# Expert block loop: row transposes batched in sets of four, with a deeper up-projection and hidden-activation pipeline

A Trainium2 kernel in raw Bass, reviewed for correctness before it was run.

## The reference

~~~python
import numpy as np
import jax
import jax.numpy as jnp
def _softmax(x, axis=-1):
    return jax.nn.softmax(x, axis=axis)
def _gelu(x):
    return jax.nn.gelu(x, approximate=True)
def _silu(x):
    return jax.nn.silu(x)
def _sigmoid(x):
    return jax.nn.sigmoid(x)
def _layernorm(x, axis=-1, eps=1e-05):
    m = jnp.mean(x, axis=axis, keepdims=True)
    v = jnp.var(x, axis=axis, keepdims=True)
    return (x - m) / jnp.sqrt(v + eps)
def _scatter_add(tgt, idx, src, axis=0):
    return tgt.at[idx].add(src)
def _segment_sum(src, seg, n):
    return jax.ops.segment_sum(src, seg, n)
kernel_name = 'mk_flamingo_gated_d1_seqx_r8_c4bdaf'
def setup_inputs(seed: int=0):
    np.random.seed(seed)
    _w = jnp.asarray
    def _rec_inputs():
        import jax
        import jax.numpy as jnp
        _rk = jax.random.key(seed)
        x = -0.0003929 + 0.9999 * jax.random.normal(jax.random.fold_in(_rk, 1), (64, 64, 128), jnp.float32)
        _lenS = 64 - jax.random.randint(jax.random.fold_in(_rk, 7), (64,), 0, max(1, 64 // 4) + 1, jnp.int32)
        _lenS2 = 64 - jax.random.randint(jax.random.fold_in(_rk, 8), (64,), 0, max(1, 64 // 4) + 1, jnp.int32)
        _ctx_1024P = jax.random.normal(jax.random.fold_in(_rk, 11), (64, 16, 128), jnp.float32)
        _ctx_1024c = jax.random.dirichlet(jax.random.fold_in(_rk, 511), 0.3 * jnp.ones((16,), jnp.float32), (64, 64))
        _ctx_1024t = jnp.einsum('bsk,bkd->bsd', _ctx_1024c, _ctx_1024P)
        _ctx_1024t = _ctx_1024t * jax.lax.rsqrt(jnp.mean(jnp.square(_ctx_1024t)) + 1e-12) * 0.953939
        ctx_1024 = 2.81802e-05 + 1.00001 * (_ctx_1024t + 0.3 * jax.random.normal(jax.random.fold_in(_rk, 611), (64, 64, 128), jnp.float32))
        _g = jax.random.normal(jax.random.fold_in(_rk, 9001), (2, 1), jnp.float32)
        _g = jnp.sign(_g) * jnp.maximum(jnp.abs(_g), 1.0) + (_g == 0) * 1.0
        g_xattn = _g[0]
        g_ffn = _g[1]
        return (x, ctx_1024, g_xattn, g_ffn)
    x, ctx_1024, g_xattn, g_ffn = _rec_inputs()
    def _L0_xattn_setup():
        import jax, jax.numpy as jnp
        import numpy as np
        B, L, D = (4, 512, 128)
        key = jax.random.key(seed)
        k1, k2 = jax.random.split(key)
        Q = jax.random.normal(k1, (B, L, D), dtype=jnp.float32)
        K = jax.random.normal(k2, (B, L, D), dtype=jnp.float32)
        return {'Q': Q, 'K': K}
    _L0_xattn_all = _L0_xattn_setup()
    _L0_xattn_in = {k: v for k, v in _L0_xattn_all.items() if k in ()}
    del _L0_xattn_all
    def _L0_ffn_setup():
        import jax, jax.numpy as jnp
        import numpy as np
        D_MODEL = 128
        N_EXPERTS = 8
        TOP_K = 2
        HIDDEN = 4 * D_MODEL
        key = jax.random.key(seed)
        ks = jax.random.split(key, 6)
        B, S = (2, 256)
        x = jax.random.normal(ks[0], (B, S, D_MODEL), dtype=jnp.float32)
        shared_w1 = jax.random.normal(ks[1], (HIDDEN, D_MODEL), dtype=jnp.float32) * 0.02
        shared_w2 = jax.random.normal(ks[2], (D_MODEL, HIDDEN), dtype=jnp.float32) * 0.02
        experts_w1 = jax.random.normal(ks[3], (N_EXPERTS, HIDDEN, D_MODEL), dtype=jnp.float32) * 0.02
        experts_w2 = jax.random.normal(ks[4], (N_EXPERTS, D_MODEL, HIDDEN), dtype=jnp.float32) * 0.02
        gate_w = jax.random.normal(ks[5], (N_EXPERTS, D_MODEL), dtype=jnp.float32) * 0.02
        return {'x': x, 'shared_w1': shared_w1, 'shared_w2': shared_w2, 'experts_w1': experts_w1, 'experts_w2': experts_w2, 'gate_w': gate_w}
    _L0_ffn_all = _L0_ffn_setup()
    _L0_ffn_in = {k: v for k, v in _L0_ffn_all.items() if k in ('shared_w1', 'shared_w2', 'experts_w1', 'experts_w2', 'gate_w')}
    del _L0_ffn_all
    return {'x': x, 'ctx_1024': ctx_1024, 'g_xattn': g_xattn, 'g_ffn': g_ffn, 'L0_ffn_shared_w1': _L0_ffn_in['shared_w1'], 'L0_ffn_shared_w2': _L0_ffn_in['shared_w2'], 'L0_ffn_experts_w1': _L0_ffn_in['experts_w1'], 'L0_ffn_experts_w2': _L0_ffn_in['experts_w2'], 'L0_ffn_gate_w': _L0_ffn_in['gate_w']}
def reference(x, ctx_1024, g_xattn, g_ffn, L0_ffn_shared_w1, L0_ffn_shared_w2, L0_ffn_experts_w1, L0_ffn_experts_w2, L0_ffn_gate_w):
    import jax
    import jax.numpy as jnp
    def _L0_xattn_ref(Q, K):
        import jax, jax.numpy as jnp
        import numpy as np
        B, L, D = (4, 512, 128)
        scores = jnp.einsum('btd,bsd->bts', K, K)
        Lq = Q.shape[1]
        mask = jnp.tril(jnp.ones((Lq, Lq), dtype=scores.dtype))
        scores = scores * mask[None, :, :]
        Q_proj = jnp.einsum('bts,bsd->btd', scores, Q)
        return Q + Q_proj
    def _L0_ffn_ref(x, shared_w1, shared_w2, experts_w1, experts_w2, gate_w):
        import jax, jax.numpy as jnp
        import numpy as np
        D_MODEL = 128
        N_EXPERTS = 8
        TOP_K = 2
        HIDDEN = 4 * D_MODEL
        B, S, D = x.shape
        T = B * S
        x_flat = x.reshape(T, D)
        shared = jnp.einsum('td,dh->th', x_flat, shared_w1.T)
        shared = jnp.einsum('th,hd->td', jax.nn.silu(shared), shared_w2.T)
        gate_logits = x_flat @ gate_w.T
        top_k_gates, top_k_idx = jax.lax.top_k(gate_logits, TOP_K)
        top_k_gates = jax.nn.softmax(top_k_gates, axis=1)
        gates = jnp.zeros((T, N_EXPERTS), dtype=x.dtype)
        gates = gates.at[jnp.arange(T)[:, None], top_k_idx].set(top_k_gates)
        h = jnp.einsum('td,ehd->teh', x_flat, experts_w1)
        expert_out = jnp.einsum('teh,edh->ted', jax.nn.silu(h), experts_w2)
        selected = jnp.einsum('ted,te->td', expert_out, gates)
        return (shared + selected).reshape(B, S, D)
    x = x + jnp.tanh(g_xattn[0]) * _L0_xattn_ref(_layernorm(x, axis=-1), ctx_1024)
    x = x + jnp.tanh(g_ffn[0]) * _L0_ffn_ref(_layernorm(x, axis=-1), L0_ffn_shared_w1, L0_ffn_shared_w2, L0_ffn_experts_w1, L0_ffn_experts_w2, L0_ffn_gate_w)
    return x
_drawn_inputs = setup_inputs
def setup_inputs(seed=0):
    import zlib
    import numpy as np
    out = dict(_drawn_inputs(seed))
    spreads = {}
    factors = {'L0_ffn_shared_w1': 24.876,
     'L0_ffn_shared_w2': 21.879,
     'L0_ffn_experts_w1': 32.011,
     'L0_ffn_experts_w2': 28.559,
     'L0_ffn_gate_w': 32.069}
    for name, (base, spread) in spreads.items():
        noise = np.random.default_rng([zlib.crc32(name.encode()), seed]).standard_normal(out[name].shape)
        drawn = base * np.exp(spread * noise) if base else spread * noise
        out[name] = jnp.asarray(drawn.astype(out[name].dtype))
    for name, factor in factors.items():
        out[name] = (out[name] * factor).astype(out[name].dtype)
    return out
~~~

## The kernel before

This version passed the check below.

~~~python
import concourse.bass as bass
from concourse import mybir
from contextlib import ExitStack
def flamingo_gated_moe(nc, xP, ctxT, g_xattn, g_ffn, sw1T, sw2T, w1T, w2T, gateT, outP):
    f32 = mybir.dt.float32
    bf16 = mybir.dt.bfloat16
    i32 = mybir.dt.int32
    ALU = mybir.AluOpType
    ACT = mybir.ActivationFunctionType
    AX = mybir.AxisListType.X
    ds = bass.ds
    P = 128
    S = 64
    D = 128
    T = xP.shape[1]
    H = sw1T.shape[1]
    E = gateT.shape[1]
    K = 2
    TILES = T // P
    HC = H // P
    G = 4
    GROUPS = TILES // G
    GW = G * D
    EPS = 1e-5
    USED = (K * T + E * (P - 1)) // P
    BLOCKS = -(-USED // 8) * 8
    P_SHIFT = P.bit_length() - 1
    FAR = -3.0e38
    PAIRS = 16
    PARTS = K * TILES // PAIRS
    CHOICES = K * TILES
    X_RING = 24
    W_RING = 6
    Y_RING = 8
    Y_SLOTS = 4
    LOADS = ((0, 1), (1, 2), (2, 4), (4, 6), (6, 8))
    load_of = [next(i for i, (a, b) in enumerate(LOADS) if a <= g < b) for g in range(GROUPS)]
    stack = ExitStack()
    with stack:
        def sb(name, shape, dt=f32):
            return stack.enter_context(nc.sbuf_tensor(name, shape, dt))
        def sem(name):
            return stack.enter_context(nc.semaphore(name))
        n_dram = nc.dram_tensor("n_rows", (T, D), f32, kind="Internal").ap()
        y_dram = nc.dram_tensor("y_rows", (K * T + BLOCKS * P, D), f32, kind="Internal").ap()
        n_rows = n_dram.rearrange("(p t) d -> p (t d)", p=P)
        y_by_choice = y_dram[0:K * T, :].rearrange("(p k t) d -> p k (t d)", p=P, k=K)
        xres = sb("xres", [P, T])
        kT = sb("kT", [D, T])
        nT = sb("nT", [D, T])
        n = sb("n", [P, T])
        sw1 = sb("sw1", [D, H])
        sw2 = sb("sw2", [P, HC * D])
        w2 = sb("w2", [P, E * HC * D])
        w1_ring = sb("w1_ring", [D, W_RING, H])
        gT = sb("gT", [D, E])
        ident = sb("ident", [P, P])
        mask = sb("mask", [P, P])
        ident4 = sb("ident4", [P, G, P], bf16)
        before = sb("before", [P, P], bf16)
        ones = sb("ones", [P, P], bf16)
        lane_row = sb("lane_row", [P, P], bf16)
        block_row = sb("block_row", [P, BLOCKS], bf16)
        choice_row = sb("choice_row", [P, CHOICES], bf16)
        block_start = sb("block_start", [1, BLOCKS])
        lane = sb("lane", [P, 1])
        pad_row = sb("pad_row", [P, BLOCKS])
        rev_expert = sb("rev_expert", [P, E])
        tanh_g = sb("tanh_g", [P, 2])
        stats = sb("stats", [P, 2, 2, G, 6])
        mv1 = sb("mv1", [P, GROUPS, G, 2])
        rstd1 = sb("rstd1", [P, GROUPS, G])
        mv2 = sb("mv2", [P, GROUPS, G, 2])
        rstd2 = sb("rstd2", [P, GROUPS, G])
        shift2 = sb("shift2", [P, GROUPS, G])
        neg_mean = sb("neg_mean", [P, GROUPS, G])
        minus_half = sb("minus_half", [P, G])
        unused = sb("unused", [P, 3])
        q = sb("q", [P, 2, GW])
        scores = sb("scores", [P, 2, GW])
        sT = sb("sT", [P, 2, HC, GW])
        cells = E * TILES
        def by_tile(name):
            return sb(name, [P, TILES, E])
        def by_expert(name):
            return sb(name, [P, E, TILES])
        logit, work, work2 = by_tile("logit"), by_tile("work"), by_tile("work2")
        pick = [by_tile("pick0"), by_tile("pick1")]
        total, upto, where, restart = by_expert("total"), by_expert("upto"), by_expert("where"), by_expert("restart")
        best = sb("best", [P, K, TILES])
        rank = sb("rank", [P, TILES])
        picked = sb("picked", [P, TILES, E], bf16)
        count_i = sb("count_i", [P, E], i32)
        padded = sb("padded", [P, E])
        upto_e = sb("upto_e", [P, E])
        ones_e = sb("ones_e", [P, E])
        start_e = sb("start_e", [P, E])
        passed = sb("passed", [1, BLOCKS, E])
        expert_f = sb("expert_f", [1, BLOCKS])
        weight_at = sb("weight_at", [1, BLOCKS], i32)
        slot = sb("slot", [P, K, TILES])
        slot_i = sb("slot_i", [P, CHOICES], i32)
        slot_lane_i = sb("slot_lane_i", [P, CHOICES], i32)
        slot_block_i = sb("slot_block_i", [P, CHOICES], i32)
        slot_lane = sb("slot_lane", [P, CHOICES], bf16)
        slot_block = sb("slot_block", [P, CHOICES], bf16)
        gate_e = sb("gate_e", [P, TILES])
        gate_d = sb("gate_d", [P, TILES])
        gates = sb("gates", [P, K, TILES])
        at_lane = kT[:, :].bitcast(bf16).rearrange("p (i d) -> p i d", d=P)
        at_block = sb("at_block", [P, CHOICES, 2 * BLOCKS], bf16)
        inverse = sb("inverse", [P, 2 * BLOCKS])
        is_pad = sb("is_pad", [P, BLOCKS])
        dest_f = sb("dest_f", [P, BLOCKS])
        tile_f = sb("tile_f", [P, BLOCKS])
        source_f = sb("source_f", [P, BLOCKS])
        dest = sb("dest", [P, BLOCKS], i32)
        source = sb("source", [P, BLOCKS], i32)
        x_ring = sb("x_ring", [P, X_RING, D])
        xT = sb("xT", [D, 2, P])
        hT = sb("hT", [P, 2, H])
        y = sb("y", [P, Y_RING, D])
        y_in = n[:, 0:Y_SLOTS * K * GW].rearrange("p (j k d) -> p j k d", j=Y_SLOTS, k=K)
        bank = [stack.enter_context(nc.psum_tensor(f"bank{i}", [P, 512], f32)) for i in range(8)]
        ps_s, ps_q, ps_n, ps_logit = bank[0], bank[1], bank[2], bank[3]
        ps_sup, ps_so = [bank[4], bank[5], bank[6]], [bank[7], bank[0]]
        ps_before, ps_total, ps_inverse = bank[1][:, 0:cells], bank[1][:, cells:2 * cells], bank[2]
        ps_x, ps_up, ps_y = [bank[3], bank[1]], [bank[4], bank[5]], [bank[6], bank[7]]
        consts_ready = sem("consts_ready")
        pool_steps = sem("pool_steps")
        small_in = sem("small_in")
        x_in = [sem(f"x_in{i}") for i in range(len(LOADS))]
        ctx_in = [sem(f"ctx_in{i}") for i in range(len(LOADS))]
        sw_in = sem("sw_in")
        w2_in = sem("w2_in")
        tanh_done = sem("tanh_done")
        s_psum = sem("s_psum")
        scores_done = sem("scores_done")
        stats1_part = sem("stats1_part")
        stats1_done = sem("stats1_done")
        rstd1_part = sem("rstd1_part")
        rstd1_done = sem("rstd1_done")
        q_done = sem("q_done")
        attn_psum = sem("attn_psum")
        x1_done = sem("x1_done")
        stats2_part = sem("stats2_part")
        stats2_done = sem("stats2_done")
        scale2_part = sem("scale2_part")
        scale2_done = sem("scale2_done")
        n_done = sem("n_done")
        n_stored = sem("n_stored")
        nT_psum = sem("nT_psum")
        nT_done = sem("nT_done")
        logit_psum = sem("logit_psum")
        route = sem("route")
        gate_gap_done = sem("gate_gap_done")
        gate_exp = sem("gate_exp")
        gates_done = sem("gates_done")
        picked_done = sem("picked_done")
        prefix_psum = sem("prefix_psum")
        prefix_read = sem("prefix_read")
        weight_at_done = sem("weight_at_done")
        onehot_part = sem("onehot_part")
        onehot_done = sem("onehot_done")
        inverse_psum = sem("inverse_psum")
        tables_done = sem("tables_done")
        sup_psum = sem("sup_psum")
        sT_done = sem("sT_done")
        sdown_done = sem("sdown_done")
        shared_done = sem("shared_done")
        gathered = [sem(f"gathered{j}") for j in range(X_RING)]
        scattered = [sem(f"scattered{j}") for j in range(Y_RING)]
        w1_in = [sem(f"w1_in{j}") for j in range(W_RING)]
        xT_psum = sem("xT_psum")
        xT_done = sem("xT_done")
        up_psum = sem("up_psum")
        hT_done = sem("hT_done")
        y_psum = sem("y_psum")
        y_done = sem("y_done")
        y_loaded = [sem(f"y_loaded{j}") for j in range(Y_SLOTS)]
        scaled_done = sem("scaled_done")
        half_done = sem("half_done")
        out_done = sem("out_done")
        stored = sem("stored")
        def at_least(eng, semaphore, value):
            if value > 0:
                eng.wait_ge(semaphore, value)
        def group(g):
            return slice(g * GW, (g + 1) * GW)
        def tile(g, t):
            return slice(g * GW + t * D, g * GW + (t + 1) * D)
        def steps_of(*stages):
            for step in range(GROUPS + max(lag for lag, _ in stages)):
                for lag, stage in stages:
                    if 0 <= step - lag < GROUPS:
                        stage(step - lag)
        block = stack.enter_context(nc.Block())
        @block.sync
        def _(sp):
            def load(i):
                a, b = LOADS[i][0] * GW, LOADS[i][1] * GW
                sp.dma_start(kT[:, a:b], ctxT[:, a:b]).then_inc(ctx_in[i], 16)
                sp.dma_start(xres[:, a:b], xP[:, a:b]).then_inc(x_in[i], 16)
            load(0)
            load(1)
            sp.dma_start(tanh_g[:, 0:1], g_xattn.rearrange("(a n) -> a n", a=1).to_broadcast([P, 1])).then_inc(small_in, 16)
            sp.dma_start(tanh_g[:, 1:2], g_ffn.rearrange("(a n) -> a n", a=1).to_broadcast([P, 1])).then_inc(small_in, 16)
            sp.dma_start(gT[:, :], gateT).then_inc(small_in, 16)
            for i in range(2, len(LOADS)):
                load(i)
            sp.dma_start(sw1[:, :], sw1T).then_inc(sw_in, 16)
            sp.dma_start(sw2[:, :], sw2T).then_inc(sw_in, 16)
            for g in range(GROUPS):
                sp.wait_ge(n_done, G * (g + 1))
                sp.dma_start(n_rows[:, group(g)], n[:, group(g)]).then_inc(n_stored, 16)
            for half in range(2):
                cols = slice(half * E * H // 2, (half + 1) * E * H // 2)
                sp.dma_start(w2[:, cols], w2T[:, cols]).then_inc(w2_in, 16)
            sp.wait_ge(weight_at_done, 1)
            weight_reg = [sp.alloc_register(f"sp_weight{i}") for i in range(2)]
            def load_w1(b):
                slot_w = b % W_RING
                reg = weight_reg[b % 2]
                sp.reg_load(reg, weight_at[0:1, b:b + 1])
                at = sp.snap(reg, min_val=0, max_val=(E - 1) * H)
                at_least(sp, up_psum, b - W_RING + 1)
                sp.dma_start(w1_ring[:, slot_w], w1T[:, ds(at, H)]).then_inc(w1_in[slot_w], 16)
            for b in range(USED):
                load_w1(b)
            for j in range(Y_RING):
                sp.wait_ge(scattered[j], 16 * len(range(j, USED, Y_RING)))
            def load_y(g):
                j = g % Y_SLOTS
                at_least(sp, out_done, g - Y_SLOTS + 1)
                for k in range(K):
                    sp.dma_start(y_in[:, j, k], y_by_choice[:, k, group(g)]).then_inc(y_loaded[j], 16)
            def store_out(g):
                sp.wait_ge(out_done, g + 1)
                sp.dma_start(outP[:, group(g)], xres[:, group(g)]).then_inc(stored, 16)
            for g in range(Y_SLOTS):
                load_y(g)
            for g in range(GROUPS):
                if g + Y_SLOTS < GROUPS:
                    load_y(g + Y_SLOTS)
                store_out(g)
            sp.wait_ge(stored, 16 * GROUPS)
        @block.gpsimd
        def _(pool):
            step = [0]
            def chained(instruction):
                step[0] += 1
                instruction.then_inc(pool_steps, 1)
                pool.wait_ge(pool_steps, step[0])
            chained(pool.memset(ident[:, :], 0.0))
            chained(pool.affine_select(out=ident[:, :], in_=ident[:, :], compare_op=ALU.not_equal, fill=1.0,
                                       base=0, pattern=[[-1, P]], channel_multiplier=1))
            chained(pool.memset(ident4[:, :, :], 0.0))
            chained(pool.affine_select(out=ident4[:, :, :], in_=ident4[:, :, :], compare_op=ALU.not_equal, fill=1.0,
                                       base=0, pattern=[[0, G], [-1, P]], channel_multiplier=1))
            chained(pool.memset(mask[:, :], 1.0))
            chained(pool.affine_select(out=mask[:, :], in_=mask[:, :], compare_op=ALU.is_ge, fill=0.0,
                                       base=0, pattern=[[1, P]], channel_multiplier=-1))
            chained(pool.affine_select(out=mask[:, S:P], in_=mask[:, S:P], compare_op=ALU.is_ge, fill=0.0,
                                       base=-S, pattern=[[0, P - S]], channel_multiplier=1))
            chained(pool.memset(minus_half[:, :], -0.5))
            pool.memset(unused[:, 1:2], 0.0).then_inc(consts_ready, 1)
            def scale1(g):
                pool.wait_ge(stats1_done, g + 1)
                pool.tensor_scalar(rstd1[:, g], mv1[:, g, :, 1], EPS, None, ALU.add).then_inc(rstd1_part, 1)
                pool.wait_ge(rstd1_part, g + 1)
                pool.tensor_tensor(rstd1[:, g], rstd1[:, g], minus_half[:, :], ALU.pow).then_inc(rstd1_done, 1)
            def scale2(g):
                pool.wait_ge(stats2_done, g + 1)
                pool.tensor_scalar(rstd2[:, g], mv2[:, g, :, 1], EPS, None, ALU.add).then_inc(scale2_part, 1)
                pool.tensor_scalar(neg_mean[:, g], mv2[:, g, :, 0], -1.0, None, ALU.mult).then_inc(scale2_part, 1)
                pool.wait_ge(scale2_part, 3 * g + 2)
                pool.tensor_tensor(rstd2[:, g], rstd2[:, g], minus_half[:, :], ALU.pow).then_inc(scale2_part, 1)
                pool.wait_ge(scale2_part, 3 * g + 3)
                pool.tensor_tensor(shift2[:, g], neg_mean[:, g], rstd2[:, g], ALU.mult).then_inc(scale2_done, 1)
            steps_of((0, scale1), (2, scale2))
            chained(pool.memset(before[:, :], 1.0))
            chained(pool.affine_select(out=before[:, :], in_=before[:, :], compare_op=ALU.is_gt, fill=0.0,
                                       base=0, pattern=[[1, P]], channel_multiplier=-1))
            chained(pool.memset(ones[:, :], 1.0))
            chained(pool.memset(ones_e[:, :], 1.0))
            chained(pool.iota(rev_expert[:, :], pattern=[[-1, E]], base=E, channel_multiplier=0,
                              allow_small_or_imprecise_dtypes=True))
            chained(pool.iota(block_start[:, :], pattern=[[P, BLOCKS]], base=0, channel_multiplier=0,
                              allow_small_or_imprecise_dtypes=True))
            chained(pool.iota(lane_row[:, :], pattern=[[1, P]], base=0, channel_multiplier=0,
                              allow_small_or_imprecise_dtypes=True))
            chained(pool.iota(block_row[:, :], pattern=[[1, BLOCKS]], base=0, channel_multiplier=0,
                              allow_small_or_imprecise_dtypes=True))
            chained(pool.iota(choice_row[:, :], pattern=[[1, CHOICES]], base=1, channel_multiplier=0,
                              allow_small_or_imprecise_dtypes=True))
            chained(pool.iota(lane[:, :], pattern=[[0, 1]], base=0, channel_multiplier=1,
                              allow_small_or_imprecise_dtypes=True))
            chained(pool.iota(pad_row[:, :], pattern=[[P, BLOCKS]], base=K * T + 1, channel_multiplier=1,
                              allow_small_or_imprecise_dtypes=True))
            pool.memset(unused[:, 2:3], 0.0).then_inc(consts_ready, 1)
            def gather(b):
                j = b % X_RING
                at_least(pool, xT_psum, b - X_RING + 1)
                pool.indirect_dma_start(out=x_ring[:, j], out_offset=None, in_=n_dram[:, :],
                                        in_offset=bass.IndirectOffsetOnAxis(ap=source[:, b:b + 1], axis=0))\
                    .then_inc(gathered[j], 16)
            def scatter(b):
                j = b % Y_RING
                pool.wait_ge(y_done, b + 1)
                pool.indirect_dma_start(out=y_dram[:, :],
                                        out_offset=bass.IndirectOffsetOnAxis(ap=dest[:, b:b + 1], axis=0),
                                        in_=y[:, j], in_offset=None).then_inc(scattered[j], 16)
            pool.wait_ge(tables_done, 1)
            pool.wait_ge(n_stored, 16 * GROUPS)
            for b in range(X_RING):
                gather(b)
            for b in range(USED):
                scatter(b)
                if b + X_RING < USED:
                    gather(b + X_RING)
            def add_second(g):
                pool.wait_ge(scaled_done, G * (g + 1))
                pool.wait_ge(half_done, G * (g + 1))
                pool.tensor_tensor(xres[:, group(g)], xres[:, group(g)], y_in[:, g % Y_SLOTS, 1], ALU.add)\
                    .then_inc(out_done, 1)
            for g in range(GROUPS):
                add_second(g)
        @block.scalar
        def _(act):
            act.preload_act_table(ACT.Silu)
            act.wait_ge(small_in, 48)
            act.activation(tanh_g[:, :], tanh_g[:, :], ACT.Tanh).then_inc(tanh_done, 1)
            def normalise(g):
                act.wait_ge(scale2_done, g + 1)
                for t in range(G):
                    act.activation(n[:, tile(g, t)], xres[:, tile(g, t)], ACT.Identity,
                                   bias=shift2[:, g, t:t + 1], scale=rstd2[:, g, t:t + 1]).then_inc(n_done, 1)
            def evacuate_nT(g):
                act.wait_ge(nT_psum, g + 1)
                act.activation(nT[:, group(g)], ps_n[:, :], ACT.Copy).then_inc(nT_done, 1)
            steps_of((4, evacuate_nT), (3, normalise))
            def shared_silu(s):
                for c in range(HC):
                    i = HC * s + c
                    act.wait_ge(sup_psum, i + 1)
                    at_least(act, sdown_done, s - 1)
                    act.activation(sT[:, s % 2, c], ps_sup[i % 3][:, :], ACT.Silu).then_inc(sT_done, 1)
            for s in range(GROUPS):
                shared_silu(s)
            act.wait_ge(gate_gap_done, 1)
            act.activation(gate_e[:, :], gate_d[:, :], ACT.Exp).then_inc(gate_exp, 1)
            act.preload_act_table(ACT.Silu)
            def silu(b):
                act.wait_ge(up_psum, b + 1)
                at_least(act, y_psum, b - 1)
                act.activation(hT[:, b % 2], ps_up[b % 2][:, :], ACT.Silu).then_inc(hT_done, 1)
            def evacuate_y(b):
                act.wait_ge(y_psum, b + 1)
                at_least(act, scattered[b % Y_RING], 16 * (b // Y_RING))
                act.activation(y[:, b % Y_RING], ps_y[b % 2][:, 0:D], ACT.Copy).then_inc(y_done, 1)
            silu(0)
            for b in range(USED):
                if b + 1 < USED:
                    silu(b + 1)
                evacuate_y(b)
            def scale_second(g):
                j = g % Y_SLOTS
                act.wait_ge(y_loaded[j], 16 * K * (g // Y_SLOTS + 1))
                for t in range(G):
                    cols = slice(t * D, (t + 1) * D)
                    act.activation(y_in[:, j, 1, cols], y_in[:, j, 1, cols], ACT.Copy,
                                   scale=gates[:, 1, g * G + t:g * G + t + 1]).then_inc(scaled_done, 1)
            act.wait_ge(gates_done, 1)
            for g in range(GROUPS):
                scale_second(g)
        @block.vector
        def _(dve):
            step = [0]
            def chained(instruction):
                step[0] += 1
                instruction.then_inc(route, 1)
                dve.wait_ge(route, step[0])
            def mean_variance(g, mv, which, part):
                for t in range(G):
                    dve.bn_stats(stats[:, which, g % 2, t, :], xres[:, tile(g, t)]).then_inc(part, 1)
                dve.wait_ge(part, G * (g + 1))
                for t in range(G):
                    last = dve.bn_aggr(mv[:, g, t, :], stats[:, which, g % 2, t, :])
                return last
            def statistics(g):
                dve.wait_ge(x_in[load_of[g]], 16)
                mean_variance(g, mv1, 0, stats1_part).then_inc(stats1_done, 1)
            def centre_and_scale(g):
                dve.wait_ge(rstd1_done, g + 1)
                at_least(dve, attn_psum, g - 1)
                for t in range(G):
                    last = dve.tensor_scalar(q[:, g % 2, t * D:(t + 1) * D], xres[:, tile(g, t)], mv1[:, g, t, 0:1],
                                             rstd1[:, g, t:t + 1], ALU.subtract, ALU.mult)
                last.then_inc(q_done, 1)
            def mask_scores(g):
                if g == 0:
                    dve.wait_ge(consts_ready, 1)
                at_least(dve, attn_psum, g - 1)
                dve.wait_ge(s_psum, g + 1)
                dve.tensor_tensor(scores[:, g % 2].rearrange("p (t d) -> p t d", d=P),
                                  ps_s[:, :].rearrange("p (t d) -> p t d", d=P),
                                  mask[:, :].unsqueeze(1).to_broadcast([P, G, P]), ALU.mult).then_inc(scores_done, 1)
            def residual(g):
                if g == 0:
                    dve.wait_ge(tanh_done, 1)
                dve.wait_ge(attn_psum, g + 1)
                dve.scalar_tensor_tensor(out=xres[:, group(g)], in0=ps_q[:, :], scalar=tanh_g[:, 0:1],
                                         in1=xres[:, group(g)], op0=ALU.mult, op1=ALU.add).then_inc(x1_done, 1)
                dve.wait_ge(x1_done, g + 1)
                mean_variance(g, mv2, 1, stats2_part).then_inc(stats2_done, 1)
            steps_of((0, statistics), (1, mask_scores), (1, centre_and_scale), (2, residual))
            def add_shared(s):
                dve.wait_ge(sdown_done, s + 1)
                dve.scalar_tensor_tensor(out=xres[:, group(s)], in0=ps_so[s % 2][:, :], scalar=tanh_g[:, 1:2],
                                         in1=xres[:, group(s)], op0=ALU.mult, op1=ALU.add).then_inc(shared_done, 1)
            dve.wait_ge(logit_psum, GROUPS)
            dve.wait_ge(consts_ready, 2)
            chained(dve.memset(restart[:, :, :], 1.0))
            chained(dve.memset(restart[:, :, 0:1], 0.0))
            chained(dve.tensor_copy(logit[:, :, :], ps_logit[:, 0:cells].rearrange("p (t e) -> p t e", e=E)))
            rev = rev_expert[:, :].unsqueeze(1).to_broadcast([P, TILES, E])
            left = logit
            for k in range(K):
                top = best[:, k].unsqueeze(2)
                chained(dve.tensor_reduce(best[:, k], left[:, :, :], AX, ALU.max))
                chained(dve.tensor_tensor(work[:, :, :], left[:, :, :], top.to_broadcast([P, TILES, E]), ALU.is_equal))
                chained(dve.tensor_tensor(work[:, :, :], work[:, :, :], rev, ALU.mult))
                chained(dve.tensor_reduce(rank[:, :], work[:, :, :], AX, ALU.max))
                chained(dve.tensor_tensor(pick[k][:, :, :], rank[:, :].unsqueeze(2).to_broadcast([P, TILES, E]), rev,
                                          ALU.is_equal))
                if k == 0:
                    chained(dve.scalar_tensor_tensor(out=work2[:, :, :], in0=pick[0][:, :, :], scalar=FAR,
                                                     in1=logit[:, :, :], op0=ALU.mult, op1=ALU.add))
                    left = work2
            dve.tensor_tensor(picked[:, :, :], pick[0][:, :, :], pick[1][:, :, :], ALU.add).then_inc(picked_done, 1)
            dve.tensor_tensor(gate_d[:, :], best[:, 1], best[:, 0], ALU.subtract).then_inc(gate_gap_done, 1)
            dve.wait_ge(prefix_psum, 1)
            expert_tile = "p (e t) -> p e t"
            chained(dve.tensor_copy(total[:, :, :], ps_total.rearrange(expert_tile, t=TILES)))
            chained(dve.tensor_tensor_scan(upto[:, :, :].rearrange("p e t -> p (e t)"),
                                           restart[:, :, :].rearrange("p e t -> p (e t)"),
                                           total[:, :, :].rearrange("p e t -> p (e t)"), 0.0, ALU.mult, ALU.add))
            chained(dve.tensor_scalar(count_i[:, :], upto[:, :, TILES - 1], float(P - 1), None, ALU.add))
            chained(dve.tensor_scalar(count_i[:, :], count_i[:, :], P_SHIFT, P_SHIFT, ALU.logical_shift_right,
                                      ALU.logical_shift_left))
            chained(dve.tensor_copy(padded[:, :], count_i[:, :]))
            chained(dve.tensor_tensor_scan(upto_e[:, :], ones_e[:, :], padded[:, :], 0.0, ALU.mult, ALU.add))
            chained(dve.tensor_tensor(start_e[:, :], upto_e[:, :], padded[:, :], ALU.subtract))
            add_shared(0)
            chained(dve.tensor_tensor(where[:, :, :], upto[:, :, :], total[:, :, :], ALU.subtract))
            chained(dve.tensor_tensor(where[:, :, :], where[:, :, :],
                                      start_e[:, :].unsqueeze(2).to_broadcast([P, E, TILES]), ALU.add))
            chained(dve.tensor_tensor(where[:, :, :], where[:, :, :],
                                      ps_before.rearrange(expert_tile, t=TILES), ALU.add))
            for k in range(K):
                chained(dve.tensor_tensor(work[:, :, :], where[:, :, :].rearrange("p e t -> p t e"), pick[k][:, :, :],
                                          ALU.mult))
                chained(dve.tensor_reduce(slot[:, k], work[:, :, :], AX, ALU.add))
            chained(dve.tensor_copy(slot_i[:, :], slot[:, :, :].rearrange("p k t -> p (k t)")))
            chained(dve.tensor_scalar(slot_lane_i[:, :], slot_i[:, :], P - 1, None, ALU.bitwise_and))
            chained(dve.tensor_scalar(slot_block_i[:, :], slot_i[:, :], P_SHIFT, None, ALU.logical_shift_right))
            chained(dve.tensor_copy(slot_lane[:, :], slot_lane_i[:, :]))
            chained(dve.tensor_copy(slot_block[:, :], slot_block_i[:, :]))
            add_shared(1)
            for part in range(PARTS):
                some = slice(part * PAIRS, (part + 1) * PAIRS)
                dve.tensor_tensor(at_lane[:, some], lane_row[:, :].unsqueeze(1).to_broadcast([P, PAIRS, P]),
                                  slot_lane[:, some].unsqueeze(2).to_broadcast([P, PAIRS, P]), ALU.is_equal)
                dve.tensor_tensor(at_block[:, some, 0:BLOCKS], block_row[:, :].unsqueeze(1).to_broadcast([P, PAIRS, BLOCKS]),
                                  slot_block[:, some].unsqueeze(2).to_broadcast([P, PAIRS, BLOCKS]), ALU.is_equal)\
                    .then_inc(onehot_part, 1)
                dve.wait_ge(onehot_part, 2 * part + 1)
                dve.tensor_scalar(at_block[:, some, BLOCKS:], at_block[:, some, 0:BLOCKS], lane[:, 0:1], None, ALU.mult)\
                    .then_inc(onehot_part, 1)
                dve.wait_ge(onehot_part, 2 * part + 2)
                dve.tensor_tensor(at_block[:, some, 0:BLOCKS], at_block[:, some, 0:BLOCKS],
                                  choice_row[:, some].unsqueeze(2).to_broadcast([P, PAIRS, BLOCKS]), ALU.mult)\
                    .then_inc(onehot_done, 1)
                add_shared(2 + part)
            chained(dve.tensor_tensor(passed[:, :, :], upto_e[0:1, :].unsqueeze(1).to_broadcast([1, BLOCKS, E]),
                                      block_start[:, :].unsqueeze(2).to_broadcast([1, BLOCKS, E]), ALU.is_le))
            chained(dve.tensor_reduce(expert_f[:, :], passed[:, :, :], AX, ALU.add))
            dve.tensor_scalar(weight_at[:, :], expert_f[:, :], float(E - 1), float(H), ALU.min, ALU.mult)\
                .then_inc(weight_at_done, 1)
            dve.wait_ge(inverse_psum, 1)
            chained(dve.tensor_copy(inverse[:, :], ps_inverse[:, 0:2 * BLOCKS]))
            choice, token_lane = inverse[:, 0:BLOCKS], inverse[:, BLOCKS:]
            chained(dve.tensor_scalar(tile_f[:, :], choice, float(TILES) + 0.5, -float(TILES), ALU.is_gt, ALU.mult))
            chained(dve.tensor_tensor(tile_f[:, :], tile_f[:, :], choice, ALU.add))
            chained(dve.scalar_tensor_tensor(out=source_f[:, :], in0=token_lane, scalar=float(TILES),
                                             in1=tile_f[:, :], op0=ALU.mult, op1=ALU.add))
            chained(dve.tensor_scalar(source[:, :], source_f[:, :], -1.0, 0.0, ALU.add, ALU.max))
            chained(dve.scalar_tensor_tensor(out=dest_f[:, :], in0=token_lane, scalar=float(CHOICES),
                                             in1=choice, op0=ALU.mult, op1=ALU.add))
            chained(dve.scalar_tensor_tensor(out=is_pad[:, :], in0=choice, scalar=0.0, in1=pad_row[:, :],
                                             op0=ALU.is_equal, op1=ALU.mult))
            dve.scalar_tensor_tensor(out=dest[:, :], in0=dest_f[:, :], scalar=-1.0, in1=is_pad[:, :],
                                     op0=ALU.add, op1=ALU.add).then_inc(tables_done, 1)
            for s in range(2 + PARTS, GROUPS):
                add_shared(s)
            def evacuate_xT(b):
                dve.wait_ge(xT_psum, b + 1)
                at_least(dve, up_psum, b - 1)
                dve.tensor_copy(xT[:, b % 2], ps_x[b % 2][:, 0:P]).then_inc(xT_done, 1)
            for b in range(USED):
                evacuate_xT(b)
            dve.wait_ge(gate_exp, 1)
            chained(dve.tensor_scalar(gate_d[:, :], gate_e[:, :], 1.0, None, ALU.add))
            chained(dve.reciprocal(gates[:, 0], gate_d[:, :]))
            chained(dve.tensor_tensor(gates[:, 1], gates[:, 0], gate_e[:, :], ALU.mult))
            dve.tensor_scalar(gates[:, :, :], gates[:, :, :], tanh_g[:, 1:2], None, ALU.mult).then_inc(gates_done, 1)
            dve.wait_ge(gates_done, 1)
            def combine(g):
                j = g % Y_SLOTS
                dve.wait_ge(y_loaded[j], 16 * K * (g // Y_SLOTS + 1))
                for t in range(G):
                    dve.scalar_tensor_tensor(out=xres[:, tile(g, t)], in0=y_in[:, j, 0, t * D:(t + 1) * D],
                                             scalar=gates[:, 0, g * G + t:g * G + t + 1], in1=xres[:, tile(g, t)],
                                             op0=ALU.mult, op1=ALU.add).then_inc(half_done, 1)
            for g in range(GROUPS):
                combine(g)
        @block.tensor
        def _(pe):
            def score(g):
                pe.wait_ge(ctx_in[load_of[g]], 16)
                if g == 0:
                    pe.wait_ge(consts_ready, 1)
                at_least(pe, scores_done, g)
                pe.matmul(ps_s[:, :], ident4[:, 0], ident4[:, :, :].rearrange("p t d -> p (t d)"), start=True, stop=False,
                          skip_group_check=True)
                for t in range(G):
                    k_t = kT[:, tile(g, t)]
                    last = pe.matmul(ps_s[:, t * P:(t + 1) * P], k_t, k_t, start=False, stop=(t == G - 1),
                                     skip_group_check=True)
                last.then_inc(s_psum, 1)
            def apply_scores(g):
                pe.wait_ge(scores_done, g + 1)
                pe.wait_ge(q_done, g + 1)
                at_least(pe, x1_done, g)
                for t in range(G):
                    cols = slice(t * P, (t + 1) * P)
                    last = pe.matmul(ps_q[:, cols], scores[:, g % 2, cols], q[:, g % 2, cols], start=True, stop=True)
                last.then_inc(attn_psum, 1)
            def transpose_n(g):
                pe.wait_ge(n_done, G * (g + 1))
                at_least(pe, nT_done, g)
                for t in range(G):
                    last = pe.transpose(ps_n[:, t * P:(t + 1) * P], n[:, tile(g, t)], ident[:, :])
                last.then_inc(nT_psum, 1)
            def logits(g):
                if g == 0:
                    pe.wait_ge(small_in, 48)
                pe.wait_ge(nT_done, g + 1)
                for t in range(G):
                    i = g * G + t
                    last = pe.matmul(ps_logit[:, i * E:(i + 1) * E], nT[:, tile(g, t)], gT[:, :], start=True, stop=True)
                last.then_inc(logit_psum, 1)
            steps_of((2, apply_scores), (0, score), (4, transpose_n), (5, logits))
            def shared_up(s):
                if s == 0:
                    pe.wait_ge(sw_in, 32)
                    pe.wait_ge(scores_done, GROUPS)
                for c in range(HC):
                    i = HC * s + c
                    at_least(pe, sT_done, i - 2)
                    pe.matmul(ps_sup[i % 3][:, :], sw1[:, c * P:(c + 1) * P], nT[:, group(s)],
                              start=True, stop=True).then_inc(sup_psum, 1)
            def shared_down(s):
                pe.wait_ge(sT_done, HC * (s + 1))
                at_least(pe, shared_done, s - 1)
                for t in range(G):
                    cols = slice(t * P, (t + 1) * P)
                    for c in range(HC):
                        last = pe.matmul(ps_so[s % 2][:, cols], sT[:, s % 2, c, cols], sw2[:, c * D:(c + 1) * D],
                                         start=(c == 0), stop=(c == HC - 1))
                last.then_inc(sdown_done, 1)
            def prefix_counts():
                pe.wait_ge(picked_done, 1)
                counted = picked[:, :, :].rearrange("p t e -> p e t")
                pe.matmul(ps_before.rearrange("p (e t) -> p e t", e=E), before[:, :], counted, start=True, stop=True)
                pe.matmul(ps_total.rearrange("p (e t) -> p e t", e=E), ones[:, :], counted, start=True, stop=True)\
                    .then_inc(prefix_psum, 1)
            def invert(part):
                pe.wait_ge(onehot_done, part + 1)
                for i in range(part * PAIRS, (part + 1) * PAIRS):
                    last = pe.matmul(ps_inverse[:, 0:2 * BLOCKS], at_lane[:, i], at_block[:, i], start=(i == 0),
                                     stop=(i == CHOICES - 1))
                if part == PARTS - 1:
                    last.then_inc(inverse_psum, 1)
            shared_up(0)
            for s in range(GROUPS):
                if s + 1 < GROUPS:
                    shared_up(s + 1)
                shared_down(s)
                if s == 1:
                    prefix_counts()
                if s >= 4:
                    invert(s - 4)
            def transpose_rows(b):
                j = b % X_RING
                pe.wait_ge(gathered[j], 16 * (b // X_RING + 1))
                at_least(pe, xT_done, b - 1)
                pe.transpose(ps_x[b % 2][:, 0:P], x_ring[:, j], ident[:, :]).then_inc(xT_psum, 1)
            weight_reg = [pe.alloc_register(f"pe_weight{i}") for i in range(4)]
            def set_weights(b):
                pe.reg_load(weight_reg[b % 4], weight_at[0:1, b:b + 1])
            def up(b):
                pe.wait_ge(xT_done, b + 1)
                pe.wait_ge(w1_in[b % W_RING], 16 * (b // W_RING + 1))
                at_least(pe, hT_done, b - 1)
                for c in range(HC):
                    cols = slice(c * P, (c + 1) * P)
                    last = pe.matmul(ps_up[b % 2][:, cols], w1_ring[:, b % W_RING, cols], xT[:, b % 2],
                                     start=True, stop=True)
                last.then_inc(up_psum, 1)
            def down(b):
                at = pe.snap(weight_reg[b % 4], min_val=0, max_val=(E - 1) * H)
                pe.wait_ge(hT_done, b + 1)
                at_least(pe, y_done, b - 1)
                for c in range(HC):
                    last = pe.matmul(ps_y[b % 2][:, 0:D], hT[:, b % 2, c * P:(c + 1) * P], w2[:, ds(at + c * D, D)],
                                     start=(c == 0), stop=(c == HC - 1))
                last.then_inc(y_psum, 1)
            pe.wait_ge(w2_in, 32)
            pe.wait_ge(weight_at_done, 1)
            pe.wait_ge(tables_done, 1)
            pe.wait_ge(shared_done, GROUPS)
            set_weights(0)
            set_weights(1)
            transpose_rows(0)
            transpose_rows(1)
            up(0)
            for b in range(USED):
                if b + 2 < USED:
                    transpose_rows(b + 2)
                    set_weights(b + 2)
                if b + 1 < USED:
                    up(b + 1)
                down(b)
def kernel(**inputs):
    import numpy as np
    import concourse.bacc as bacc
    from concourse.bass_utils import run_bass_kernel_spmd
    P = 128
    x = np.asarray(inputs["x"])
    B, S, D = x.shape
    T = B * S
    w1, w2 = np.asarray(inputs["L0_ffn_experts_w1"]), np.asarray(inputs["L0_ffn_experts_w2"])
    sw1, sw2 = np.asarray(inputs["L0_ffn_shared_w1"]), np.asarray(inputs["L0_ffn_shared_w2"])
    E, H, _ = w1.shape
    laid_out = {
        "xP": x.reshape(T // P, P, D).transpose(1, 0, 2).reshape(P, T),
        "ctxT": np.asarray(inputs["ctx_1024"]).reshape(T, D).T,
        "g_xattn": np.asarray(inputs["g_xattn"]),
        "g_ffn": np.asarray(inputs["g_ffn"]),
        "sw1T": sw1.T,
        "sw2T": sw2.reshape(D, H // P, P).transpose(2, 1, 0).reshape(P, H),
        "w1T": w1.transpose(2, 0, 1).reshape(D, E * H),
        "w2T": w2.reshape(E, D, H // P, P).transpose(3, 0, 2, 1).reshape(P, E * H),
        "gateT": np.asarray(inputs["L0_ffn_gate_w"]).T,
    }
    nc = bacc.Bacc("TRN2", target_bir_lowering=False, num_devices=1)
    arrays, args = {}, []
    for name, a in laid_out.items():
        a = np.ascontiguousarray(a)
        arrays[f"in_{name}"] = a
        args.append(nc.dram_tensor(f"in_{name}", a.shape, mybir.dt.from_np(a.dtype), kind="ExternalInput").ap())
    out = nc.dram_tensor("out", (P, T), mybir.dt.float32, kind="ExternalOutput").ap()
    flamingo_gated_moe(nc, *args, out)
    r = run_bass_kernel_spmd(nc, [arrays], core_ids=[0])
    return r.results[0]["out"].reshape(P, T // P, D).transpose(1, 0, 2).reshape(B, S, D)
~~~

## The change

The routed-expert loop should spend less time on handshakes and keep the PE further ahead of ScalarE. Gathered rows are now transposed four blocks at a time into one full PSUM bank, and VectorE evacuates each set with a single copy into a three-deep `xT` ring. The up-projection runs two blocks ahead of the down-projection, with four PSUM banks in `ps_up` and four `hT` slots. The two extra banks are ones the earlier phases have finished with.

~~~diff
--- before.py
+++ after.py
@@ -32,8 +32,13 @@
     X_RING = 24
     W_RING = 6
     Y_RING = 8
     Y_SLOTS = 4
+    UP_SLOTS = 4
+    UP_AHEAD = 2
+    SET = 4
+    SETS = -(-USED // SET)
+    T_AHEAD = 5
     LOADS = ((0, 1), (1, 2), (2, 4), (4, 6), (6, 8))
     load_of = [next(i for i, (a, b) in enumerate(LOADS) if a <= g < b) for g in range(GROUPS)]
     stack = ExitStack()
     with stack:
@@ -116,17 +121,18 @@
         source_f = sb("source_f", [P, BLOCKS])
         dest = sb("dest", [P, BLOCKS], i32)
         source = sb("source", [P, BLOCKS], i32)
         x_ring = sb("x_ring", [P, X_RING, D])
-        xT = sb("xT", [D, 2, P])
-        hT = sb("hT", [P, 2, H])
+        xT = sb("xT", [D, 3, SET * P])
+        hT = sb("hT", [P, UP_SLOTS, H])
         y = sb("y", [P, Y_RING, D])
         y_in = n[:, 0:Y_SLOTS * K * GW].rearrange("p (j k d) -> p j k d", j=Y_SLOTS, k=K)
         bank = [stack.enter_context(nc.psum_tensor(f"bank{i}", [P, 512], f32)) for i in range(8)]
         ps_s, ps_q, ps_n, ps_logit = bank[0], bank[1], bank[2], bank[3]
         ps_sup, ps_so = [bank[4], bank[5], bank[6]], [bank[7], bank[0]]
         ps_before, ps_total, ps_inverse = bank[1][:, 0:cells], bank[1][:, cells:2 * cells], bank[2]
-        ps_x, ps_up, ps_y = [bank[3], bank[1]], [bank[4], bank[5]], [bank[6], bank[7]]
+        ps_x, ps_y = [bank[3], bank[1]], [bank[6], bank[7]]
+        ps_up = [bank[4], bank[5], bank[0], bank[2]]
         consts_ready = sem("consts_ready")
         pool_steps = sem("pool_steps")
         small_in = sem("small_in")
         x_in = [sem(f"x_in{i}") for i in range(len(LOADS))]
@@ -184,8 +190,10 @@
         stored = sem("stored")
         def at_least(eng, semaphore, value):
             if value > 0:
                 eng.wait_ge(semaphore, value)
+        def blocks_of(s):
+            return range(s * SET, min(USED, (s + 1) * SET))
         def group(g):
             return slice(g * GW, (g + 1) * GW)
         def tile(g, t):
             return slice(g * GW + t * D, g * GW + (t + 1) * D)
@@ -299,9 +307,9 @@
                               allow_small_or_imprecise_dtypes=True))
             pool.memset(unused[:, 2:3], 0.0).then_inc(consts_ready, 1)
             def gather(b):
                 j = b % X_RING
-                at_least(pool, xT_psum, b - X_RING + 1)
+                at_least(pool, xT_psum, (b - X_RING) // SET + 1)
                 pool.indirect_dma_start(out=x_ring[:, j], out_offset=None, in_=n_dram[:, :],
                                         in_offset=bass.IndirectOffsetOnAxis(ap=source[:, b:b + 1], axis=0))\
                     .then_inc(gathered[j], 16)
             def scatter(b):
@@ -351,18 +359,19 @@
             act.activation(gate_e[:, :], gate_d[:, :], ACT.Exp).then_inc(gate_exp, 1)
             act.preload_act_table(ACT.Silu)
             def silu(b):
                 act.wait_ge(up_psum, b + 1)
-                at_least(act, y_psum, b - 1)
-                act.activation(hT[:, b % 2], ps_up[b % 2][:, :], ACT.Silu).then_inc(hT_done, 1)
+                at_least(act, y_psum, b - UP_SLOTS + 1)
+                act.activation(hT[:, b % UP_SLOTS], ps_up[b % UP_SLOTS][:, :], ACT.Silu).then_inc(hT_done, 1)
             def evacuate_y(b):
                 act.wait_ge(y_psum, b + 1)
                 at_least(act, scattered[b % Y_RING], 16 * (b // Y_RING))
                 act.activation(y[:, b % Y_RING], ps_y[b % 2][:, 0:D], ACT.Copy).then_inc(y_done, 1)
-            silu(0)
+            for b in range(UP_AHEAD):
+                silu(b)
             for b in range(USED):
-                if b + 1 < USED:
-                    silu(b + 1)
+                if b + UP_AHEAD < USED:
+                    silu(b + UP_AHEAD)
                 evacuate_y(b)
             def scale_second(g):
                 j = g % Y_SLOTS
                 act.wait_ge(y_loaded[j], 16 * K * (g // Y_SLOTS + 1))
@@ -502,14 +511,15 @@
             dve.scalar_tensor_tensor(out=dest[:, :], in0=dest_f[:, :], scalar=-1.0, in1=is_pad[:, :],
                                      op0=ALU.add, op1=ALU.add).then_inc(tables_done, 1)
             for s in range(2 + PARTS, GROUPS):
                 add_shared(s)
-            def evacuate_xT(b):
-                dve.wait_ge(xT_psum, b + 1)
-                at_least(dve, up_psum, b - 1)
-                dve.tensor_copy(xT[:, b % 2], ps_x[b % 2][:, 0:P]).then_inc(xT_done, 1)
-            for b in range(USED):
-                evacuate_xT(b)
+            def evacuate_xT(s):
+                cols = len(blocks_of(s)) * P
+                dve.wait_ge(xT_psum, s + 1)
+                at_least(dve, up_psum, (s - 2) * SET)
+                dve.tensor_copy(xT[:, s % 3, 0:cols], ps_x[s % 2][:, 0:cols]).then_inc(xT_done, 1)
+            for s in range(SETS):
+                evacuate_xT(s)
             dve.wait_ge(gate_exp, 1)
             chained(dve.tensor_scalar(gate_d[:, :], gate_e[:, :], 1.0, None, ALU.add))
             chained(dve.reciprocal(gates[:, 0], gate_d[:, :]))
             chained(dve.tensor_tensor(gates[:, 1], gates[:, 0], gate_e[:, :], ALU.mult))
@@ -600,31 +610,34 @@
                 if s == 1:
                     prefix_counts()
                 if s >= 4:
                     invert(s - 4)
-            def transpose_rows(b):
-                j = b % X_RING
-                pe.wait_ge(gathered[j], 16 * (b // X_RING + 1))
-                at_least(pe, xT_done, b - 1)
-                pe.transpose(ps_x[b % 2][:, 0:P], x_ring[:, j], ident[:, :]).then_inc(xT_psum, 1)
+            def transpose_rows(s):
+                at_least(pe, xT_done, s - 1)
+                for b in blocks_of(s):
+                    j = b % X_RING
+                    pe.wait_ge(gathered[j], 16 * (b // X_RING + 1))
+                    last = pe.transpose(ps_x[s % 2][:, b % SET * P:(b % SET + 1) * P], x_ring[:, j], ident[:, :])
+                last.then_inc(xT_psum, 1)
             weight_reg = [pe.alloc_register(f"pe_weight{i}") for i in range(4)]
             def set_weights(b):
                 pe.reg_load(weight_reg[b % 4], weight_at[0:1, b:b + 1])
             def up(b):
-                pe.wait_ge(xT_done, b + 1)
+                pe.wait_ge(xT_done, b // SET + 1)
                 pe.wait_ge(w1_in[b % W_RING], 16 * (b // W_RING + 1))
-                at_least(pe, hT_done, b - 1)
+                at_least(pe, hT_done, b - UP_SLOTS + 1)
                 for c in range(HC):
                     cols = slice(c * P, (c + 1) * P)
-                    last = pe.matmul(ps_up[b % 2][:, cols], w1_ring[:, b % W_RING, cols], xT[:, b % 2],
+                    last = pe.matmul(ps_up[b % UP_SLOTS][:, cols], w1_ring[:, b % W_RING, cols],
+                                     xT[:, b // SET % 3, b % SET * P:(b % SET + 1) * P],
                                      start=True, stop=True)
                 last.then_inc(up_psum, 1)
             def down(b):
                 at = pe.snap(weight_reg[b % 4], min_val=0, max_val=(E - 1) * H)
                 pe.wait_ge(hT_done, b + 1)
                 at_least(pe, y_done, b - 1)
                 for c in range(HC):
-                    last = pe.matmul(ps_y[b % 2][:, 0:D], hT[:, b % 2, c * P:(c + 1) * P], w2[:, ds(at + c * D, D)],
+                    last = pe.matmul(ps_y[b % 2][:, 0:D], hT[:, b % UP_SLOTS, c * P:(c + 1) * P], w2[:, ds(at + c * D, D)],
                                      start=(c == 0), stop=(c == HC - 1))
                 last.then_inc(y_psum, 1)
             pe.wait_ge(w2_in, 32)
             pe.wait_ge(weight_at_done, 1)
@@ -632,16 +645,18 @@
             pe.wait_ge(shared_done, GROUPS)
             set_weights(0)
             set_weights(1)
             transpose_rows(0)
+            for b in range(UP_AHEAD):
+                up(b)
             transpose_rows(1)
-            up(0)
             for b in range(USED):
+                if (b + T_AHEAD) % SET == 0 and (b + T_AHEAD) // SET < SETS:
+                    transpose_rows((b + T_AHEAD) // SET)
                 if b + 2 < USED:
-                    transpose_rows(b + 2)
                     set_weights(b + 2)
-                if b + 1 < USED:
-                    up(b + 1)
+                if b + UP_AHEAD < USED:
+                    up(b + UP_AHEAD)
                 down(b)
 def kernel(**inputs):
     import numpy as np
     import concourse.bacc as bacc
~~~

## The check

The check is the build for the chip, then a run in the instruction-level simulator with its race detector on. The run must end, and the outputs must be finite and agree with the reference within bounds. The ways it can end:

A. it passes
B. a data race: two accesses to the same memory (SBUF, PSUM or DRAM) that nothing orders, a PSUM bank conflict among them
C. a semaphore race: a wait that different increments can meet, or an increment or clear that is not ordered with a wait and can change what the wait sees
D. deadlock or hang: instructions wait on each other for ever, whether the build finds the cycle, the simulator stops, or the run times out
E. NaN or inf turns up in an output or on the way
F. wrong values: finite, but they differ from the reference by more than the check allows
G. a read of memory that was never written or still holds another tile's data, or an access out of bounds
H. the build refuses the kernel: no space, an operand or instruction that the hardware rules do not allow, or a check of the builder such as low-precision accumulation
I. the chip stops the program with an error

## The review, before the run

Sizes: T=4096, USED=71, BLOCKS=72, SETS=18. The last set holds three blocks, 68 to 70.

**PSUM banks.** In the expert loop `ps_x` is banks 3 and 1, `ps_up` is 4, 5, 0, 2, and `ps_y` is 6, 7. All eight are distinct. The new risk is banks 0 and 2.
- Bank 0 was `ps_so[1]`, last read by `add_shared(7)`. The PE waits `shared_done, GROUPS` before the loop.
- Bank 2 was `ps_inverse`, copied out before `tables_done`, which the PE also waits on. Its earlier use as `ps_n` ended under `nT_done` in `logits`.
- Bank 3 (`ps_logit`) and bank 1 (`ps_before`, `ps_total`) were read by VectorE before `tables_done`.
- Banks 4 to 6 are covered by the `sT_done` wait in `shared_down`.

**`ps_x`.** Set s reuses the bank of set s-2. `at_least(pe, xT_done, s - 1)` means sets 0..s-2 are evacuated. VectorE waits `xT_psum, s + 1`, incremented on the set's last transpose, so no read starts while the bank is still being filled. Four fp32 transposes in one bank is the existing `transpose_n` pattern. For set 17, `cols` is 384, so unwritten columns are not read.

**`xT` ring of 3.** Set s overwrites set s-3, whose last block is 4s-9. That needs `up_psum` >= 4s-8, which is exactly `(s - 2) * SET`. The reader uses `b // SET % 3` and waits `xT_done, b // SET + 1`.

**`ps_up` and `hT`, four slots.** `up(b)` needs `silu(b-4)` finished, so `hT_done` >= b-3, which is the line. `silu(b)` overwrites `hT` read by `down(b-4)`, so `y_psum` >= b-3, also the line. Every index uses `% UP_SLOTS`. `ps_y` and `y` keep their old guards.

**`x_ring`.** `xT_psum` now counts sets, and the gather guard is `(b - X_RING) // SET + 1`. At b=24 this is 1. At b=27 it is 1, and at b=28 it is 2. At b=23 floor division gives -1+1=0, so no wait. The same wait orders the next use of `gathered[j]` after the PE's wait on it. No other engine consumes `xT_psum` at the old granularity.

**Other users of changed counters.** `up_psum`, `hT_done` and `y_psum` still rise once per block. `load_w1` therefore stays correct with `b - W_RING + 1`. `weight_reg[b % 4]` is loaded two blocks ahead, as before.

**Transpose schedule.** Sets 0 and 1 precede the loop. Inside it, b=4k-1 transposes set k+1, from b=3 (set 2) to b=63 (set 17); b=67 is rejected by `< SETS`. `up(4k)` runs at b=4k-2, and set k was transposed at b=4k-5.

**Deadlock.** Set s is transposed at b=4s-5 and needs `gather(4s+3)`. The pool issues that after `scatter(4s-21)`, which needs `down(4s-21)`, sixteen PE trips earlier. At b=19, set 6 needs gather 27, after scatter 3. `evacuate_xT(3)` needs four ups, all issued before set 3 is transposed at b=7. On ScalarE, `silu(b+2)` precedes `evacuate_y(b)`. It needs `up(b+2)`, issued in the same PE trip before `down(b)`, and `down(b-2)`. `down(b)` needs `silu(b)` and `evacuate_y(b-2)`. The tail guards match on both engines. No cycle.

**Space.** `xT` grows from 1 to 6 KiB and `hT` from 4 to 8 KiB per partition. The total is about 190 KiB, under the roughly 208 KiB usable that the Trainium skill's SBUF page gives for trn2. No semaphores are added.

**Rules and numerics.** Each matmul or transpose output in the expert loop is 128 fp32 columns inside one bank, and the set copy reads at most 512 columns, one bank. Arithmetic and its order are unchanged. Gathered rows and index tables are unchanged, so no new NaN source appears.

The place that deserves the least trust is the mixed set and block counting: `xT_psum` and `xT_done` per set against `up_psum` per block, especially the `(s - 2) * SET` guard and the short last set. Both work out exactly.

Chances: A 0.93, B 0.02, C 0.01, D 0.015, E 0.002, F 0.01, G 0.005, H 0.007, I 0.001.

Forecast: A

## The result

The version passed the check. It also gave the right result on a Trainium2 chip.

## An earlier try

An earlier version of this change deadlocked:

~~~text
DeadlockException: Deadlock detected!
simulate(): machine quiescent with 7 timeline(s) still parked — deadlock:
  core 0 I-1491: parked on SemWait { wait: SyncWait { sync_type: semaphore, id: 190, ant_name: Some("up_psum"), wait_mode: sem_ge_imm, wait_value: Some(5), wait_reg: None }, receive_overhead_ns: 4 }
  core 0 I-155: parked on SemWait { wait: SyncWait { sync_type: semaphore, id: 190, ant_name: Some("up_psum"), wait_mode: sem_ge_imm, wait_value: Some(5), wait_reg: None }, receive_overhead_ns: 0 }
  core 0 I-2316: parked on SemWait { wait: SyncWait { sync_type: semaphore, id: 188, ant_name: Some("xT_psum"), wait_mode: sem_ge_imm, wait_value: Some(2), wait_reg: None }, receive_overhead_ns: 7 }
  core 0 I-2318: parked on DeviceAcquire { device: Engine { engine: DVE, component: WAIT_STAGE }, role: OTHER, parts: DeviceParts { mask: 65535, mode: 0 } }
  core 0 I-2320: parked on DeviceAcquire { device: Engine { engine: DVE, component: WAIT_STAGE }, role: OTHER, parts: DeviceParts { mask: 65535, mode: 0 } }
[cut]
~~~

From that version to this one:

~~~diff
--- before.py
+++ after.py
@@ -37,7 +37,7 @@
     UP_AHEAD = 2
     SET = 4
     SETS = -(-USED // SET)
-    T_AHEAD = 3
+    T_AHEAD = 5
     LOADS = ((0, 1), (1, 2), (2, 4), (4, 6), (6, 8))
     load_of = [next(i for i, (a, b) in enumerate(LOADS) if a <= g < b) for g in range(GROUPS)]
     stack = ExitStack()
@@ -648,9 +648,10 @@
             transpose_rows(0)
             for b in range(UP_AHEAD):
                 up(b)
+            transpose_rows(1)
             for b in range(USED):
-                if (b + T_AHEAD) % SET == 2 and (b + T_AHEAD) // SET + 1 < SETS:
-                    transpose_rows((b + T_AHEAD) // SET + 1)
+                if (b + T_AHEAD) % SET == 0 and (b + T_AHEAD) // SET < SETS:
+                    transpose_rows((b + T_AHEAD) // SET)
                 if b + 2 < USED:
                     set_weights(b + 2)
                 if b + UP_AHEAD < USED:
~~~

## Which parts matter

Each of these was run through the same check:

- the change without its part at lines 303 to 356 (from `at_least(pool, xT_psum, b - X_RING + 1)`) of the kernel before: read memory that it had not written, or went out of bounds ("RuntimeError: Attempt to read data for sbuf tensor hT (id: 79) accessed memory that's uninitialized")
- the change without its part at lines 361 to 511 (from `silu(0)`) of the kernel before: was refused by the build ("AssertionError: tensor_copy free size mismatch: AP[0] has 512 elements per partition, AP[1] has 128 elements per partition /   line 687, in kernel: flamingo_gated_moe(nc, *args, out) /   line 384, in flamingo_gated_moe: @block.vector")
- the change without its part at lines 604 to 618 (from `def transpose_rows(b):`) of the kernel before: was refused by the build ("AssertionError: matmul output free dimension mismatch: expected 512 (rhs free dimension), but got 128 /   line 686, in kernel: flamingo_gated_moe(nc, *args, out) /   line 537, in flamingo_gated_moe: @block.tensor")

## Why

**Transpose schedule.** The earlier try decides this one. Its loop test, `(b + T_AHEAD) % SET == 2` with `T_AHEAD = 3`, fires at b=3, 7, ..., 63 and transposes sets 2 to 17. The present test, `(b + T_AHEAD) % SET == 0` with 5, fires at the same trips for the same sets. What differs in effect is the added `transpose_rows(1)` before the loop. Without it, set 1 was never transposed.

In PE order the earlier version ran `transpose_rows(0)`, `up(0)`, `up(1)`, then `up(2)` at b=0, `up(3)` at b=1 and `up(4)` at b=2. `up(4)` waits for `xT_done` to reach 4//4+1 = 2. The second increment comes from `evacuate_xT(1)`, which waits for `xT_psum` to reach 2. The next transpose in PE order is `transpose_rows(2)` at b=3, behind `up(4)`. The PE therefore waits on VectorE, and VectorE waits on a PE instruction queued behind that wait.

The log fits. There is a wait for `xT_psum` >= 2, and two for `up_psum` >= 5, the values that `silu(4)` and `load_w1(10)` need after only four ups. The log does not say which of those two lines is which.

In the present version set 1 precedes the loop, and set s (from 2 on) is transposed at b=4s-5. Its first user, `up(4s)`, runs at b=4s-2.

**`hT` slots.** `silu` writes `hT[:, b % UP_SLOTS]` and `down` reads the same slot. With the part from line 303 to 356 left out, `silu` still wrote `hT[:, b % 2]`, so slots 2 and 3 were never written. `down(2)` is the first reader of slot 2, and the run stopped with "accessed memory that's uninitialized" on `hT`. Reuse is held by `at_least(act, y_psum, b - UP_SLOTS + 1)`: `silu(b)` waits for `down(b-4)`.

**`ps_up` banks.** `up(b)` overwrites the bank that `silu(b-4)` reads, and `at_least(pe, hT_done, b - UP_SLOTS + 1)` orders that. Bank 0 is free after `pe.wait_ge(shared_done, GROUPS)`. Bank 2 is free after `pe.wait_ge(tables_done, 1)`, because VectorE copies `ps_inverse` out earlier in its program than the `tables_done` increment.

**`xT` and `ps_x`.** Set s overwrites the `xT` slot of set s-3, whose last block is 4s-9. `at_least(dve, up_psum, (s - 2) * SET)` waits for exactly that block. `at_least(pe, xT_done, s - 1)` protects the PSUM bank of set s-2. In this schedule the `xT_psum` wait already implies the `up_psum` wait: from s=3 on, set s is transposed at b=4s-5, after `up(4s-4)` in PE order. A smaller guard was not run.

**`x_ring`.** `xT_psum` now ends at 18 instead of 71. The old guard `b - X_RING + 1` would block by gather 31 at the latest: it asks there for 8 sets, and set 7 holds block 31 itself. That guard alone was not run: the run that restored it also restored the old `silu`, and the `hT` read failed first.

**Shapes.** The other two left-out parts were refused by the build, for a 512 against 128 element mismatch. They show that the evacuation and the up-projection must match the new shape of `xT`. They say nothing about ordering.

**Not settled.** No run isolates the `xT` ring guard, the four-bank guard, the short last set or the bank hand-over. For those, the counting above and the full pass are the evidence. No run shows any gain in speed.

## On a chip

The check counts a PSUM bank conflict as a data race. On the chip, the Trainium skill's PSUM page says, overlapping accesses by two engines are not arbitrated: they raise a collision error and can return wrong data. Here the bank waits counted from the code keep the engines apart, and the shown run on a Trainium2 chip gave the right result.

## The review in hindsight

The forecast was right. The step that decided it was "Sets 0 and 1 precede the loop. Inside it, b=4k-1 transposes set k+1, from b=3 (set 2) to b=63 (set 17)". It accounts for every set from 0 to 17 exactly once, and the earlier try deadlocked precisely because set 1 was missing from that list.

The four-slot argument, "Every index uses `% UP_SLOTS`", is likewise supported by the run in which `silu` kept the old index.

One small flaw: the place named as least trusted was the mixed set and block counting, "especially the `(s - 2) * SET` guard and the short last set". The shown failure of this design lay in the schedule before the loop. The sentence "`up(4k)` runs at b=4k-2, and set k was transposed at b=4k-5" gives b=-1 for k=1, so that case rests wholly on the call outside the loop. The review listed the call but did not say that progress hangs on it.

## What to carry to other kernels

When a software pipeline issues work some trips ahead, list every index that the prologue and the loop issue, and check that none is skipped between them: here set 1 fell in that gap and the kernel deadlocked. For each consumer wait on an in-order engine, find the increment it needs and confirm that neither the producer nor anything the producer waits for is queued behind that same wait. When a ring gets deeper, change the writer's index, the reader's index and both reuse guards together; a writer left on the old modulus made the reader touch unwritten memory.
